# A change to a kernel

A Trainium2 kernel in raw Bass. Each change is traced through the code before it is run; then its result is given, and at the end why.

## The inputs

From the reference program:

~~~python
kernel_name = 'mk_early_fusion_embed_d1_tok_img512_r4_3cd7f2'
~~~

The reference program's inputs, by name, type and shape:

~~~text
x: float32 [8, 3, 224, 224]
x_txt: int32 [8, 512]
L0_tok_w: float32 [128, 768]
L0_tok_b: float32 [128]
L0_txt_w: float32 [50257, 128]
L0_attn_Wqkv: float32 [128, 384]
L0_attn_Wpos: float32 [128, 128]
L0_attn_u_bias: float32 [8, 16]
L0_attn_v_bias: float32 [8, 16]
L0_attn_Wproj: float32 [128, 128]
L0_attn_bproj: float32 [128]
L0_ffn_fc1_w: float32 [512, 128]
L0_ffn_fc1_b: float32 [512]
L0_ffn_fc2_w: float32 [64, 512]
L0_ffn_fc2_b: float32 [64]
~~~

## The kernel

This version passes the check below. Parts that the changes do not touch are left out, as marked.

~~~python
from contextlib import ExitStack
import concourse.bass as bass
from concourse import mybir
F32 = mybir.dt.float32
BF16 = mybir.dt.bfloat16
I32 = mybir.dt.int32
ALU = mybir.AluOpType
ACT = mybir.ActivationFunctionType
AXIS_X = mybir.AxisListType.X
BATCH = 8
CH = 128
HEADS = 8
DH = CH // HEADS
IMG = 196
TXT = 512
SEQ = IMG + TXT
TILES = 6
TP = SEQ // TILES
HALF = SEQ // 2
KP = 6
HID = 512
LOW = CH // 2
EPS = 1e-5
SCALE = DH**-0.5
GROUP = 4
ROWS = 120
STEPS = 6
SLOTS = 6
Q_RUNS = ((0, 3), (0, 2), (0, 1))
K_RUNS = ((0, 3), (1, 2), (2, 1))
RUNS = len(Q_RUNS)
Q_PLACE = (0, 1, 2)
K_PLACE = (2, 1, 0)
PLACES = (Q_PLACE, K_PLACE)
PACKED = SLOTS * DH
EXTRA = 3
VW = 32
UNITS = HEADS // GROUP
def rows_of(t):
    return min(ROWS, SEQ - t * ROWS)
class Tally:
    def __init__(self, sem, per, before=0):
        self.sem, self.per, self.before, self.n = sem, per, before, 0
    def start(self, it):
        self.base, self.n = it * self.per + self.before, 0
    def inc(self, instruction):
        instruction.then_inc(self.sem, 1)
        self.n += 1
        return self.base + self.n
    def close(self):
        assert self.n == self.per, (self.n, self.per)
def alone(eng):
    eng.nop(nofuse=True)
def tiles3(ap, width):
    return ap[:, :, 0:3 * width].rearrange("p a (b c) -> p a b c", b=3)
def spread(ap, n):
    return ap.unsqueeze(2).broadcast_to([ap.shape[0], ap.shape[1], n])
def spread_to(ap, shape, axis):
    return ap.unsqueeze(axis).broadcast_to(shape)
SIDE = {"emb": 1, "emb_turn": 2, "norm_turn": 2, "proj": 4, "v": 2, "heads": 3, "back": 2, "out": 2,
        "low": 1, "fc1": 4, "fc2": 1}
HALF_TILES = TILES // 2
CHUNKS = HID // 128
LOWS = TILES // 2
SPLITS = (0, 1)
SPLIT_Q, SPLIT_K = SPLITS
SLOTS_U = STEPS * GROUP
SLOTS_B = UNITS * SLOTS_U
HALF_Q = STEPS // 2 * ROWS
STEPS_B = UNITS * STEPS
THIRD = 2 * GROUP
THIRDS_U = SLOTS_U // THIRD
THIRDS_B = UNITS * THIRDS_U
LEAD = 20
LAG = 2
PV_FROM = 2
COLS = 2 * ROWS
PAIR = 2
RAW_RING = 4
PAIRS_B = SLOTS_B // PAIR
SHIFT_RING = 3
FIN_STEPS = 8
PRESETS = RAW_RING + 2 * UNITS
AT_PROJ = (0, 1, 2, 3)
AT_HEADS = (9, 10, 11)
AT_BACK = (13, 14)
AT_OUT = (16, 17)
AT_LOW = 27
AT_FC1 = (28, 30, 32, 33)
AT_EMB = (34, 35)
AT_EMB_TURN = (36, 37)
AT_FC2 = (38, 39, 40, 41, 42, 43)
AT_V = (44, 45)
AT_NORM_TURN = (46, 47)
AT_FIRST = (2, 5)
AT_REST = (3, 6)
AT_SECOND = (4, 7)
AT_LAST = (5, 8)
AT_FIN_MEAN, AT_FIN_SQUARE, AT_FIN_VAR, AT_FIN_LOW = 18, 20, 22, 25
AT_GELU = 34
AT_MEAN, AT_SQUARE, AT_VAR = 38, 40, 42
def count(b, per, n):
    value = b * per + n
    return None if isinstance(value, int) and value <= 0 else value
def exists(b, n=0, per=1):
    return not isinstance(b, int) or 0 <= b * per + n < BATCH * per
def layer(nc, io, out):
    dram = {name: nc.dram_tensor("scratch_" + name, shape, dt, kind="Internal").ap() for name, shape, dt in (
# ... lines 109 to 113 left out
    with ExitStack() as ctx:
        def sb(name, shape, dt=F32):
            return ctx.enter_context(nc.sbuf_tensor("s_" + name, shape, dt))
        def psum(name, shape, dt=F32):
            return ctx.enter_context(nc.psum_tensor(name, shape, dt))
        def sem(name):
            return ctx.enter_context(nc.semaphore(name))
        ident = sb("ident", [128, 128])
# ... lines 122 to 129 left out
        out_t = [sb(f"out_t{g}", [128, SEQ]) for g in range(UNITS)]
# ... lines 131 to 133 left out
        w_proj = sb("w_proj", [CH, CH])
        b_proj = sb("b_proj", [TP, CH])
        fc1_b = sb("fc1_b", [128, CHUNKS])
        fc2_t = sb("fc2_t", [128, CHUNKS, LOW])
        fc2_b = sb("fc2_b", [TP, LOW])
        w_up = sb("w_up", [LOW, HID])
# ... lines 140 to 159 left out
        heads_all = sb("heads", [128, TILES, CH])
        heads = heads_all[0:TP]
# ... lines 162 to 171 left out
        fin_total, fin_mean, fin_var, fin_rstd = (sb(f"fin_{x}", [TP, TILES]) for x in
                                                  ("total", "mean", "var", "rstd"))
        low = sb("low", [TP, LOWS, LOW])
        low_t = sb("low_t", [LOW, LOWS * TP])
        hidden = sb("hidden", [128, CHUNKS, LOWS * TP])
        flat = hidden[:].rearrange("p c n -> p (c n)")
        heads_n = flat[:, 0:SEQ].rearrange("p (j n) -> p j n", j=TILES)
        pairs = flat[0:TP, SEQ:SEQ + LOWS * CH].rearrange("p (s c) -> p s c", s=LOWS)
        delta = sb("delta", [TP, LOWS, LOW])
        ps_pos = psum("ps_pos", [128, 2, 512])
        ps_key = psum("ps_key", [128, 2, 512])
        ps_turn = psum("ps_turn", [128, 2, 512])
        ps_out = psum("ps_out", [128, 512])
        ps_side = psum("ps_side", [128, 512])
        def three(width):
            return ps_side[:, 0:3 * width].rearrange("p (b c) -> p b c", b=3)
        consts_in, finish_consts_in = sem("consts_in"), sem("finish_consts_in")
        pos_in = sem("pos_in")
        presets, half_set = sem("presets"), sem("half_set")
        patches_in, index_in, gathered = (sem(x) for x in ("patches_in", "index_in", "gathered"))
        q_in = [[sem(f"q_in{g}_{half}") for half in range(2)] for g in range(UNITS)]
        k_in = [sem(f"k_in{g}") for g in range(UNITS)]
        shifted_in = [sem(f"shifted_in{i}") for i in range(SHIFT_RING)]
        pos_stored, bias_stored, result_stored = sem("pos_stored"), sem("bias_stored"), sem("result_stored")
        parts_stored = [sem(f"parts_stored{i}") for i in range(2)]
# ... lines 197 to 199 left out
        key_scored = sem("key_scored")
        summed = sem("summed")
        lowered = sem("lowered")
        turned = sem("turned")
        expd = sem("expd")
        weighed = sem("weighed")
        out_read = sem("out_read")
        filled = {job: sem(f"filled_{job}") for job in SIDE}
        emptied = {job: sem(f"emptied_{job}") for job in SIDE}
        pos_projected, up_done, up_ok = (sem(x) for x in ("pos_projected", "up_done", "up_ok"))
# ... lines 210 to 219 left out
        biased, fin_step, fin_centered, fin_squared, fin_var_ok, fin_rstd_ok, fin_normed = (sem(x) for x in (
            "biased", "fin_step", "fin_centered", "fin_squared", "fin_var_ok", "fin_rstd_ok", "fin_normed"))
        var_step = sem("var_step")
        low_ok, both_ok, activated, result_ok = (sem(x) for x in (
            "low_ok", "both_ok", "activated", "result_ok"))
        def reached(job, b, i=0):
            return count(b, SIDE[job], i + 1)
        block = ctx.enter_context(nc.Block())
        @block.sync
        def _(sp):
            def load_pack(dst, src, runs, heads, at, arrived):
                rows = src.rearrange("s (d h) n -> (s d) h n", h=HEADS)
                s = 0
                for first, n in runs:
                    sp.dma_start(dst[s * DH:(s + n) * DH, :, at], rows[first * DH:(first + n) * DH, heads, at]
                                 ).then_inc(arrived, 16)
                    s += n
            def load_q(b, g, half):
                used_by = SLOTS_U * (g - UNITS) + SLOTS_U // 2 * (half + 1)
                if (used := count(b, SLOTS_B, used_by)) is not None:
                    sp.wait_ge(key_scored, used)
                    alone(sp)
                sp.wait_ge(parts_stored[SPLIT_Q], count(b, 16, 16))
                alone(sp)
                at = slice(0, HALF_Q) if half == 0 else slice(HALF_Q, SEQ)
                load_pack(q_pack[g], dram["qk"][b, SPLIT_Q], Q_RUNS, slice(g * GROUP, (g + 1) * GROUP), at,
                          q_in[g][half])
            def load_k(b, g):
                if (used := count(b, SLOTS_B, SLOTS_U * (g - 1))) is not None:
                    sp.wait_ge(key_scored, used)
                    alone(sp)
                sp.wait_ge(parts_stored[SPLIT_K], count(b, 16, 16))
                alone(sp)
                load_pack(k_pack[g], dram["qk"][b, SPLIT_K], K_RUNS, slice(g * GROUP, (g + 1) * GROUP), slice(0, SEQ),
                          k_in[g])
# ... lines 255 to 266 left out
            for dst, src in ((pe_t, io["pe_t"]), (w_pos, io["w_pos"]), (cols[:], io["cols"]),
                             (u_heads, io["u_heads"]), (v_heads, io["v_heads"]), (ident[:], io["ident"]),
                             (tok_w[:], io["tok_w"]), (w_qkv[:], io["w_qkv"])):
                sp.dma_start(dst, src).then_inc(consts_in, 16)
            for dst, src in ((fc1_t, io["fc1_t"]), (interp_t, io["interp_t"]), (w_proj[:], io["w_proj"]),
                             (fc1_b[:], io["fc1_b"]), (fc2_t[:], io["fc2_t"]),
                             (b_proj[:], io["b_proj"].partition_broadcast(TP)),
                             (fc2_b[:], io["fc2_b"].partition_broadcast(TP))):
                sp.dma_start(dst, src).then_inc(finish_consts_in, 16)
            sp.wait_ge(pos_stored, 16)
            load_pack(pos_pack, dram["pos"], K_RUNS, slice(0, HEADS), slice(0, SEQ), pos_in)
            sp.wait_ge(bias_parted, 2)
            sp.dma_start(dram["bias"].rearrange("s h n -> h s n"), bias_parts).then_inc(bias_stored, 16)
            sp.wait_ge(bias_stored, 16)
            sp.dma_start(pos_pack[PACKED:PACKED + EXTRA], dram["bias"]).then_inc(pos_in, 16)
            for half in range(2):
                load_q(0, 0, half)
# ... lines 284 to 288 left out
            def batch(b):
                for k in range(STEPS_B):
                    if exists(b, (k + SHIFT_RING - 1) // STEPS, UNITS):
                        load_shifted(b, k + SHIFT_RING - 1)
                    if k == 0 and not (isinstance(b, int) and b == 0):
                        load_q(b, 1, 1)
                    if k == 1:
                        load_k(b, 1)
                    if k == 3 and exists(b + 1):
                        load_q(b + 1, 0, 0)
                    if k == 6 and exists(b + 1):
                        load_q(b + 1, 0, 1)
                    if k == 7 and exists(b + 1):
                        load_k(b + 1, 0)
                    if k == 9 and exists(b + 1):
                        load_q(b + 1, 1, 0)
# ... lines 305 to 310 left out
        def _(pool):
            def gather(b):
                if (used := reached("emb", b - 1)) is not None:
                    pool.wait_ge(filled["emb"], used)
                alone(pool)
                pool.dma_start(patches[:], io["patches"][b]).then_inc(patches_in, 16)
# ... lines 317 to 330 left out
            def keep_h(b):
                pool.wait_ge(emptied["emb_turn"], reached("emb_turn", b, 1))
                if (used := count(b, 1, 0)) is not None:
                    pool.wait_ge(h_moved, used)
                alone(pool)
                pool.tensor_copy(h_next[:], h[:]).then_inc(h_kept, 1)
            def move_h(b):
                pool.wait_ge(h_kept, count(b, 1, 1))
                if (used := count(b, 1, 0)) is not None:
                    pool.wait_ge(biased, used)
                alone(pool)
                pool.tensor_copy(h_now[:], h_next[:]).then_inc(h_moved, 1)
            def inverse_root(b, src, ready, dst, done):
                pool.wait_ge(ready, count(b, 1, 1))
                pool.tensor_tensor(dst[:], src[:], minus_half[:], ALU.pow).then_inc(done, 1)
            def store_parts(b, t):
                pool.wait_ge(third_part, count(b, 2, 1 + t + 1))
                alone(pool)
                pool.dma_start(dram["qk"][b, t].rearrange("s c n -> c s n"), parts[t][:]
                               ).then_inc(parts_stored[t], 16)
            def spread_v(b, g):
                pool.wait_ge(emptied["v"], reached("v", b, 1))
                if (used := count(b, THIRDS_B, THIRDS_U * (g - 1))) is not None:
                    pool.wait_ge(weighed, used)
                alone(pool)
                pool.tensor_copy(v_ones[g][:, :, :, 0:DH],
                                 v_rows[:, :, g * GROUP * DH:(g + 1) * GROUP * DH]
                                 .rearrange("p j (h d) -> p j h d", h=GROUP)).then_inc(v_spread, 1)
            def add_bias(b):
                pool.wait_ge(h_moved, count(b, 1, 1))
                pool.tensor_tensor(fin_h[:], h_now[:], spread_to(b_proj[:], [TP, TILES, CH], 1),
                                   ALU.add).then_inc(biased, 1)
            def store_result(b):
                pool.wait_ge(result_ok, count(b, 1, 1))
                alone(pool)
                pool.dma_start(out[b].rearrange("(p j) c -> p j c", j=TILES), fin_h[:]
                               ).then_inc(result_stored, 16)
                pool.wait_ge(result_stored, count(b, 16, 16))
            def center(b):
                pool.wait_ge(mean_step, count(b, 2, 2))
                if (used := count(b, 1, -2)) is not None:
                    pool.wait_ge(low_ok, used)
                    pool.wait_ge(both_ok, used)
                pool.tensor_tensor(normed, h[:], spread(mean[:], CH), ALU.subtract).then_inc(centered_ok, 1)
            def normalize(b):
                inverse_root(b, var, var_ok, rstd, rstd_ok)
                pool.wait_ge(rstd_ok, count(b, 1, 1))
                pool.tensor_tensor(normed, normed, spread(rstd[:], CH), ALU.mult).then_inc(normed_ok, 1)
            def fin_center(b):
                pool.wait_ge(fin_step, count(b, FIN_STEPS, 5))
                pool.tensor_tensor(heads, fin_h[:], spread(fin_mean[:], CH), ALU.subtract
                                   ).then_inc(fin_centered, 1)
            def fin_normalize(b):
                inverse_root(b, fin_var, fin_var_ok, fin_rstd, fin_rstd_ok)
                pool.wait_ge(fin_rstd_ok, count(b, 1, 1))
                pool.tensor_tensor(normed, heads, spread(fin_rstd[:], CH), ALU.mult).then_inc(fin_normed, 1)
                pool.wait_ge(fin_normed, count(b, 1, 1))
                pool.tensor_tensor(fin_h[:], fin_h[:], normed, ALU.add).then_inc(both_ok, 1)
            pool.memset(minus_half[:], -0.5).then_inc(half_set, 1)
            gather(0)
# ... lines 391 to 407 left out
            def batch(b):
                before, next_, after = exists(b - 1), exists(b + 1), exists(b + 2)
                if before:
                    add_bias(b - 1)
                move_h(b)
                if next_:
                    keep_h(b + 1)
                if after:
                    gather(b + 2)
                if next_:
                    store_parts(b + 1, SPLIT_Q)
                spread_v(b, 1)
                if next_:
                    store_parts(b + 1, SPLIT_K)
                if before:
                    fin_center(b - 1)
                    fin_normalize(b - 1)
                if after:
                    center(b + 2)
                    normalize(b + 2)
                if before:
                    store_result(b - 1)
                if next_:
                    spread_v(b + 1, 0)
# ... lines 432 to 434 left out
            batch(BATCH - 2)
            batch(BATCH - 1)
            add_bias(BATCH - 1)
            fin_center(BATCH - 1)
            fin_normalize(BATCH - 1)
            store_result(BATCH - 1)
        @block.tensor
        def _(pe):
            side = {"emptied": None}
            def fill(job, b, i=0):
                if side["emptied"] is not None:
                    pe.wait_ge(*side["emptied"])
                side["emptied"] = (emptied[job], reached(job, b, i))
            def embed(b, half):
                if half == 0:
                    fill("emb", b)
                    pe.wait_ge(patches_in, count(b, 16, 16))
                for c in range(half * KP // 2, (half + 1) * KP // 2):
                    last = pe.matmul(ps_side[:, 0:IMG], tok_w[:, c, :], patches[:, c, :],
                                     start=(c == 0), stop=(c == KP - 1))
                if half == 1:
                    last.then_inc(filled["emb"], 1)
            def turn_embedding(b, a):
                fill("emb_turn", b, a)
                pe.wait_ge(emptied["emb"], reached("emb", b))
                alone(pe)
                for i in range(3):
                    j = 3 * a + i
                    n = (IMG - j + TILES - 1) // TILES
                    last = pe.transpose(three(CH)[0:n, i, :], emb_t[:, j:IMG:TILES], ident[:])
                last.then_inc(filled["emb_turn"], 1)
            def turn_normed(b, a):
                fill("norm_turn", b, a)
                pe.wait_ge(normed_ok, count(b, 1, 1))
                for i in range(3):
                    last = pe.transpose(three(TP)[:, i, :], normed[:, 3 * a + i, :], ident[0:TP, 0:TP])
                last.then_inc(filled["norm_turn"], 1)
            def project(b, i):
                fill("proj", b, i)
                pe.wait_ge(emptied["norm_turn"], reached("norm_turn", b, 1))
                m, a = i // 2, i % 2
                pe.matmul(ps_side[:, 0:HALF], w_qkv[:, m * CH:(m + 1) * CH],
                          normed_t[:, a * HALF:(a + 1) * HALF], start=True, stop=True).then_inc(filled["proj"], 1)
            def project_v(b, a):
                fill("v", b, a)
                pe.wait_ge(emptied["norm_turn"], reached("norm_turn", b, 1))
                for i in range(3):
                    last = pe.matmul(three(CH)[0:TP, i, :], normed_t[:, 3 * a + i:SEQ:TILES],
                                     w_qkv[:, 2 * CH:3 * CH], start=True, stop=True)
                last.then_inc(filled["v"], 1)
            def turn_heads(b, c):
                fill("heads", b, c)
                pe.wait_ge(out_read, count(b, THIRDS_B, THIRDS_B))
                for i in range(2):
                    for g in range(UNITS):
                        at = (i * UNITS + g) * 128
                        last = pe.transpose(ps_side[0:TP, at:at + 128], out_t[g][:, 2 * c + i:SEQ:TILES], ident[:])
                last.then_inc(filled["heads"], 1)
            def turn_back(b, a):
                fill("back", b, a)
                pe.wait_ge(emptied["heads"], reached("heads", b, 2))
                for i in range(3):
                    last = pe.transpose(three(TP)[:, i, :], heads[:, 3 * a + i, :], ident[0:TP, 0:TP])
                last.then_inc(filled["back"], 1)
            def project_out(b, a):
                fill("out", b, a)
                pe.wait_ge(emptied["back"], reached("back", b, 1))
                for i in range(3):
                    last = pe.matmul(three(CH)[0:TP, i, :], heads_n[:, 3 * a + i, :], w_proj[:],
                                     start=True, stop=True)
                last.then_inc(filled["out"], 1)
            def turn_low(b):
                fill("low", b)
                pe.wait_ge(low_ok, count(b, 1, 1))
                alone(pe)
                for s in range(LOWS):
                    last = pe.transpose(ps_side[0:LOW, s * TP:(s + 1) * TP], low[:, s, :], ident[0:TP, 0:TP])
                last.then_inc(filled["low"], 1)
            def widen(b, c):
                fill("fc1", b, c)
                pe.wait_ge(emptied["low"], reached("low", b))
                pe.matmul(ps_side[:, 0:LOWS * TP], w_up[:, c * 128:(c + 1) * 128], low_t[:],
                          start=True, stop=True).then_inc(filled["fc1"], 1)
            def narrow(b, i):
                s, half = i // 2, i % 2
                if i == 0:
                    fill("fc2", b)
                    pe.wait_ge(activated, count(b, 1, 1))
                for c in range(half * CHUNKS // 2, (half + 1) * CHUNKS // 2):
                    last = pe.matmul(ps_side[0:TP, s * LOW:(s + 1) * LOW], hidden[:, c, s * TP:(s + 1) * TP],
                                     fc2_t[:, c, :], start=(c == 0), stop=(c == CHUNKS - 1))
                if i == 2 * LOWS - 1:
                    last.then_inc(filled["fc2"], 1)
            def score_positions(b, n):
                g, t, hh = n // SLOTS_U % UNITS, n // GROUP % STEPS, n % GROUP
                if t in (0, STEPS // 2) and hh == 0:
                    pe.wait_ge(q_in[g][t // (STEPS // 2)], count(b, 16 * RUNS, 16 * RUNS * (n // SLOTS_B + 1)))
                if (used := count(b, SLOTS_B, n)) is not None:
                    pe.wait_ge(pos_read, used)
                rows = rows_of(t)
                for a in range(2):
                    last = pe.matmul(ps_pos[0:rows, a, 0:HALF], q_pack[g][:, hh, t * ROWS:t * ROWS + rows],
                                     pos_pack[:, g * GROUP + hh, a * HALF:(a + 1) * HALF], start=True, stop=True)
                last.then_inc(pos_scored, 1)
            def score_keys(b, n):
# ... lines 540 to 542 left out
                if (used := count(b, SLOTS_B, n)) is not None:
                    pe.wait_ge(summed, used)
                rows = rows_of(t)
                for a in range(2):
# ... lines 547 to 549 left out
            def turn(b, n):
                t, hh = n // GROUP % STEPS, n % GROUP
                rows = rows_of(t)
                pe.wait_ge(lowered, count(b, SLOTS_B, n + 1))
                if (used := count(b, SLOTS_B, n)) is not None:
                    pe.wait_ge(expd, used)
# ... lines 556 to 560 left out
            def weigh(b, m, j):
                u = m // THIRDS_U
                cols_ = rows_of(m * 2 % STEPS) + rows_of(m * 2 % STEPS + 1)
                if j == 0:
                    pe.wait_ge(expd, count(b, SLOTS_B, THIRD * (m + 1)))
                    if (used := count(b, THIRDS_B, m)) is not None:
                        pe.wait_ge(out_read, used)
# ... lines 568 to 573 left out
            def tail(b, n):
                if exists(b, n - LAG, SLOTS_B):
                    turn(b, n - LAG)
                j = n % THIRD - PV_FROM
                if 0 <= j < TILES and exists(b, n - THIRD, SLOTS_B):
                    weigh(b, n // THIRD - 1, j)
# ... lines 580 to 603 left out
            def batch(b):
                for n in range(SLOTS_B):
                    if exists(b, n + LEAD, SLOTS_B):
                        score_positions(b, n + LEAD)
                    score_keys(b, n)
                    tail(b, n)
                    side_jobs(b, n)
# ... lines 611 to 625 left out
            pe.wait_ge(finish_consts_in, 16 * 7)
            pe.matmul(ps_key[0:LOW, 0, :], interp_t, fc1_t, start=True, stop=True).then_inc(up_done, 1)
            for a in range(2):
                turn_normed(0, a)
# ... lines 630 to 645 left out
            with pe.Fori(1, BATCH - 2) as b:
                side["emptied"] = (emptied["norm_turn"], reached("norm_turn", b + 1, 1))
                batch(b)
            side["emptied"] = (emptied["norm_turn"], reached("norm_turn", BATCH - 1, 1))
            batch(BATCH - 2)
            batch(BATCH - 1)
            last_b = BATCH - 1
            for n in range(SLOTS_B, SLOTS_B + THIRD):
                tail(last_b, n)
            for c in range(3):
                turn_heads(last_b, c)
            for a in range(2):
                turn_back(last_b, a)
            for a in range(2):
                project_out(last_b, a)
            turn_low(last_b)
            for c in range(CHUNKS):
                widen(last_b, c)
            for i in range(2 * LOWS):
                narrow(last_b, i)
        @block.scalar
        def _(act):
            def bias_embedding(b):
                act.wait_ge(filled["emb"], reached("emb", b))
                if (used := reached("emb_turn", b - 1, 1)) is not None:
                    act.wait_ge(filled["emb_turn"], used)
                act.activation(emb_t[:], ps_side[:, 0:IMG], ACT.Identity,
                               bias=cols[:, 0:1]).then_inc(emptied["emb"], 1)
            def square(b):
                act.wait_ge(centered_ok, count(b, 1, 1))
                act.activation(squares, normed, ACT.Square).then_inc(squared, 1)
            def take_normed(b, a):
                act.wait_ge(filled["norm_turn"], reached("norm_turn", b, a))
                if (used := count(b, 4, 0)) is not None:
                    act.wait_ge(filled["proj"], used)
                if (used := count(b, 2, 0)) is not None:
                    act.wait_ge(filled["v"], used)
                act.activation(normed_t[:].rearrange("c (p a b) -> c a b p", a=2, b=3)[:, a], three(TP),
                               ACT.Copy).then_inc(emptied["norm_turn"], 1)
            def take_projection(b, i):
                act.wait_ge(filled["proj"], reached("proj", b, i))
                if i == 0:
                    act.wait_ge(filled["norm_turn"], reached("norm_turn", b, 1))
                m, a = i // 2, i % 2
                act.activation((q_x, k_x)[m][:, a * HALF:(a + 1) * HALF], ps_side[:, 0:HALF],
                               ACT.Copy).then_inc(emptied["proj"], 1)
            def first(b, t):
                if (used := count(b, 16, 0)) is not None:
                    act.wait_ge(parts_stored[t], used)
                if t == SPLIT_K:
                    act.wait_ge(pos_stored, 16)
                act.wait_ge(emptied["proj"], reached("proj", b, (1, 3)[t]))
                act.activation(parts[t][:, PLACES[t][0], :], (q_x, k_x)[t], ACT.Identity, bias=(cols[:, 1:2], 0.0)[t]
                               ).then_inc(first_part, 1)
            def second(b, t):
                act.wait_ge(rest_ok, count(b, 2, 1 + t + 1))
                act.activation(parts[t][:, PLACES[t][1], :], rest, ACT.Copy).then_inc(second_part, 1)
            def take_v(b, a):
                act.wait_ge(filled["v"], reached("v", b, a))
                if (used := count(b, UNITS, 0)) is not None:
                    act.wait_ge(v_spread, used)
                act.activation(v_rows[:, 3 * a:3 * a + 3, :], three(CH)[0:TP], ACT.Copy
                               ).then_inc(emptied["v"], 1)
            def take_back(b, a):
                act.wait_ge(filled["back"], reached("back", b, a))
                act.activation(heads_n[:, 3 * a:3 * a + 3, :], three(TP), ACT.Copy).then_inc(emptied["back"], 1)
            def fin_square(b):
                act.wait_ge(fin_centered, count(b, 1, 1))
                if exists(b + 2):
                    act.wait_ge(rest_ok, count(b, 2, 1 + 5))
                act.activation(normed, heads, ACT.Square).then_inc(fin_squared, 1)
            def take_low(b):
                act.wait_ge(filled["low"], reached("low", b))
                act.activation(low_t[:], ps_side[0:LOW, 0:LOWS * TP], ACT.Copy).then_inc(emptied["low"], 1)
            def gelu(b):
                act.wait_ge(emptied["fc1"], reached("fc1", b, 3))
                act.activation(hidden[:], hidden[:], ACT.Gelu).then_inc(activated, 1)
            def read_positions(b, n):
                w, t, hh = n // PAIR, n // GROUP % STEPS, n % PAIR
                if hh == 0:
                    if (used := count(b, 16 * PAIRS_B // RAW_RING, 16 * (w // RAW_RING))) is not None:
                        act.wait_ge(raw_stored[w % RAW_RING], used)
                act.wait_ge(pos_scored, count(b, SLOTS_B, n + 1))
                rows = rows_of(t)
                act.activation(raw[w % RAW_RING][0:rows, hh, 1:SEQ + 1].rearrange("p (a n) -> p a n", a=2),
                               ps_pos[0:rows, :, 0:HALF], ACT.Copy).then_inc(pos_read, 1)
            def store_raw(b, w):
                g, t, half = w // (2 * STEPS) % UNITS, w // 2 % STEPS, w % 2
                rows = dram["raw"][g].rearrange("h (n w) -> n h w", w=SEQ + 1)[t * ROWS:t * ROWS + rows_of(t)]
                act.wait_ge(pos_read, count(b, SLOTS_B, PAIR * (w + 1)))
                alone(act)
                act.dma_start(rows[:, PAIR * half:PAIR * (half + 1)], raw[w % RAW_RING][0:rows_of(t)]
                              ).then_inc(raw_stored[w % RAW_RING], 16)
            def exponentials(b, n):
                m, t, hh = n // THIRD, n // GROUP % STEPS, n % GROUP
                rows = rows_of(t)
                act.wait_ge(turned, count(b, SLOTS_B, n + 1))
                if n % THIRD == 0:
                    if (used := count(b, THIRDS_B, m - 1)) is not None:
                        act.wait_ge(weighed, used)
                at = t % 2 * ROWS
                act.activation(probs_t[m % 2][0:TP, hh, :, at:at + rows].rearrange("p (a b) n -> p a b n", a=2),
                               tiles3(ps_turn, ROWS)[0:TP, :, :, 0:rows], ACT.Exp, scale=SCALE).then_inc(expd, 1)
            def read_out(b, m):
                g, k = m // THIRDS_U % UNITS, m * 2 % STEPS
                cols_ = rows_of(k) + rows_of(k + 1)
                act.wait_ge(weighed, count(b, THIRDS_B, m + 1))
                if k == 0:
                    if (used := count(b, 3, 3 * (m // THIRDS_B))) is not None:
                        act.wait_ge(filled["heads"], used)
                act.activation(out_t[g][:, k * ROWS:k * ROWS + cols_], ps_out[:, 0:cols_],
                               ACT.Copy).then_inc(out_read, 1)
            def tail(b, n):
                if exists(b, n - LAG, SLOTS_B):
                    exponentials(b, n - LAG)
                if n % THIRD == 0 and exists(b, n - 2 * THIRD, SLOTS_B):
                    read_out(b, n // THIRD - 2)
# ... lines 763 to 786 left out
            def batch(b):
                for n in range(SLOTS_B):
                    if exists(b, n + LEAD, SLOTS_B):
                        read_positions(b, n + LEAD)
                    tail(b, n)
                    if n % PAIR == PAIR - 1 and exists(b, n + LEAD, SLOTS_B):
                        store_raw(b, (n + LEAD) // PAIR)
                    side_jobs(b, n)
# ... lines 795 to 797 left out
            act.activation(parts[1][:, K_PLACE[0], :].rearrange("c (a n) -> c a n", a=2), ps_pos[:, :, 0:HALF],
                           ACT.Copy)
            act.activation(pos_x, ps_pos[:, :, 0:HALF], ACT.Copy).then_inc(first_part, 1)
            bias_embedding(0)
            act.wait_ge(rest_ok, 1)
            act.activation(parts[1][:, K_PLACE[1], :], pos_rest, ACT.Copy).then_inc(second_part, 1)
            act.wait_ge(bias_made, 1)
            act.activation(bias_x.rearrange("c (a n) -> c a n", a=2), ps_turn[0:HEADS, :, 0:HALF], ACT.Copy)
            act.activation(bias_parts[:, 0, :].rearrange("c (a n) -> c a n", a=2), ps_turn[0:HEADS, :, 0:HALF],
                           ACT.Copy).then_inc(bias_parted, 1)
            square(0)
            act.wait_ge(up_done, 1)
            act.activation(w_up[:], ps_key[0:LOW, 0, :], ACT.Copy, scale=0.5).then_inc(up_ok, 1)
            for a in range(2):
                take_normed(0, a)
# ... lines 813 to 832 left out
            batch(0)
            with act.Fori(1, BATCH - 2) as b:
                batch(b)
            batch(BATCH - 2)
            batch(BATCH - 1)
            last_b = BATCH - 1
            for n in range(SLOTS_B, SLOTS_B + THIRD + 1):
                tail(last_b, n)
            for a in range(2):
                take_back(last_b, a)
            fin_square(last_b)
            take_low(last_b)
            gelu(last_b)
        @block.vector
        def _(dve):
            means = Tally(mean_step, 2)
            fin = Tally(fin_step, FIN_STEPS)
            def place_embedding(b, a):
                dve.wait_ge(gathered, count(b, 16 * TILES, 16 * TILES))
                dve.wait_ge(filled["emb_turn"], reached("emb_turn", b, a))
                whole = IMG // TILES
                if a == 0:
                    last = dve.tensor_copy(h[0:whole + 1, 0:3, :], three(CH)[0:whole + 1])
                else:
                    dve.tensor_copy(h[0:whole, 3:6, :], three(CH)[0:whole])
                    rest_tiles = IMG % TILES - 3
                    last = dve.tensor_copy(h[whole:whole + 1, 3:3 + rest_tiles, :],
                                           three(CH)[whole:whole + 1, 0:rest_tiles])
                last.then_inc(emptied["emb_turn"], 1)
            def means_of(b):
                means.start(b)
                dve.wait_ge(emptied["emb_turn"], reached("emb_turn", b, 1))
                m = means.inc(dve.reduce_sum(total[:], h[:], AXIS_X))
                dve.wait_ge(mean_step, m)
                means.inc(dve.tensor_scalar(mean[:], total[:], 1.0 / CH, None, ALU.mult))
                means.close()
            def variance(b):
                dve.wait_ge(squared, count(b, 1, 1))
                dve.reduce_sum(total[:], squares, AXIS_X).then_inc(var_step, 1)
                dve.wait_ge(var_step, count(b, 1, 1))
                dve.tensor_scalar(var[:], total[:], 1.0 / CH, EPS, ALU.mult, ALU.add).then_inc(var_ok, 1)
            def take_rest(b, t):
                dve.wait_ge(first_part, count(b, 2, 1 + t + 1))
                dve.wait_ge(third_part, count(b, 2, 1 + t))
                if t == SPLIT_K:
                    ins = dve.tensor_tensor(rest, k_x, parts[t][:, PLACES[t][0], :], ALU.subtract)
                else:
                    ins = dve.scalar_tensor_tensor(out=rest, in0=q_x, scalar=cols[:, 1:2], in1=parts[t][:, PLACES[t][0], :],
                                                   op0=ALU.add, op1=ALU.subtract)
                ins.then_inc(rest_ok, 1)
            def third(b, t):
                dve.wait_ge(second_part, count(b, 2, 1 + t + 1))
                dve.tensor_tensor(parts[t][:, PLACES[t][2], :], rest, parts[t][:, PLACES[t][1], :], ALU.subtract
                                  ).then_inc(third_part, 1)
            def divide_heads(b, c):
                if c == 0:
                    fin.start(b)
                    if exists(b + 2):
                        dve.wait_ge(rest_ok, count(b, 2, 1 + 6))
                dve.wait_ge(filled["heads"], reached("heads", b, c))
                src = ps_side[0:TP].rearrange("p (x w) -> p x w", w=VW)
                m = fin.inc(dve.reciprocal(inv[:], src[:, :, DH]))
                dve.wait_ge(fin_step, m)
                dve.tensor_tensor(heads[:, 2 * c:2 * c + 2, :].rearrange("p j (x d) -> p (j x) d", d=DH),
                                  src[:, :, 0:DH], spread(inv[:], DH), ALU.mult).then_inc(emptied["heads"], 1)
            def add_projection(b, a):
                dve.wait_ge(biased, count(b, 1, 1))
                dve.wait_ge(filled["out"], reached("out", b, a))
                dve.tensor_tensor(fin_h[:, 3 * a:3 * a + 3, :], fin_h[:, 3 * a:3 * a + 3, :],
                                  three(CH)[0:TP], ALU.add).then_inc(emptied["out"], 1)
            def fin_means(b):
                dve.wait_ge(emptied["out"], reached("out", b, 1))
                m = fin.inc(dve.reduce_sum(fin_total[:], fin_h[:], AXIS_X))
                dve.wait_ge(fin_step, m)
                fin.inc(dve.tensor_scalar(fin_mean[:], fin_total[:], 1.0 / CH, None, ALU.mult))
            def fin_variance(b):
                dve.wait_ge(fin_squared, count(b, 1, 1))
                m = fin.inc(dve.reduce_sum(fin_total[:], normed, AXIS_X))
                dve.wait_ge(fin_step, m)
                dve.tensor_scalar(fin_var[:], fin_total[:], 1.0 / CH, EPS, ALU.mult, ALU.add
                                  ).then_inc(fin_var_ok, 1)
            def low_band(b):
                dve.wait_ge(fin_normed, count(b, 1, 1))
                y = normed.rearrange("p (s r) c -> p s r c", r=2)
                m = fin.inc(dve.tensor_tensor(pairs, y[:, :, 0, :], y[:, :, 1, :], ALU.add))
                dve.wait_ge(fin_step, m)
                z = pairs.rearrange("p s (c e) -> p s c e", e=2)
                dve.tensor_tensor(low[:], z[:, :, :, 0], z[:, :, :, 1], ALU.add).then_inc(low_ok, 1)
            def take_fc1(b, c):
                dve.wait_ge(filled["fc1"], reached("fc1", b, c))
                dve.tensor_scalar(hidden[:, c, :], ps_side[:, 0:LOWS * TP], fc1_b[:, c:c + 1], None,
                                  ALU.add).then_inc(emptied["fc1"], 1)
            def result(b):
                dve.wait_ge(filled["fc2"], reached("fc2", b))
                dve.tensor_tensor(delta[:], ps_side[0:TP, 0:LOWS * LOW].rearrange("p (s c) -> p s c", s=LOWS),
                                  spread_to(fc2_b[:], [TP, LOWS, LOW], 1), ALU.add).then_inc(emptied["fc2"], 1)
                dve.wait_ge(emptied["fc2"], reached("fc2", b))
                dve.wait_ge(low_ok, count(b, 1, 1))
                m = fin.inc(dve.scalar_tensor_tensor(out=delta[:], in0=low[:], scalar=-0.5, in1=delta[:],
                                                     op0=ALU.mult, op1=ALU.add))
                dve.wait_ge(fin_step, m)
                dve.wait_ge(both_ok, count(b, 1, 1))
                for r in range(2):
                    quads = fin_h[:].rearrange("p (s r) c -> p s r c", r=2)[:, :, r, :].rearrange(
                        "p s (c e) -> p s c e", e=2)
                    change = delta[:].unsqueeze(3).broadcast_to([TP, LOWS, LOW, 2])
                    last = dve.scalar_tensor_tensor(out=quads, in0=change, scalar=0.5, in1=quads,
                                                    op0=ALU.mult, op1=ALU.add)
                last.then_inc(result_ok, 1)
                fin.close()
            def sum_and_lower(b, n):
                k, t, hh = n // GROUP, n // GROUP % STEPS, n % GROUP
                rows, tile = rows_of(t), shifted[k % SHIFT_RING]
                if hh == 0:
                    dve.wait_ge(shifted_in[k % SHIFT_RING],
                                count(b, 16 * STEPS_B // SHIFT_RING, 16 * (k // SHIFT_RING + 1)))
                dve.wait_ge(key_scored, count(b, SLOTS_B, n + 1))
                alone(dve)
                both = tile[0:rows, hh, :].rearrange("p (a n) -> p a n", a=2)
                dve.tensor_tensor_reduce(out=both, in0=ps_key[0:rows, :, 0:HALF], in1=both, scale=1.0,
                                         scalar=-3.0e38, op0=ALU.add, op1=ALU.max,
                                         accum_out=top[0:rows, hh:hh + 1]).then_inc(summed, 1)
                dve.wait_ge(summed, count(b, SLOTS_B, n + 1))
                dve.tensor_scalar(tile[0:rows, hh, :], tile[0:rows, hh, :], top[0:rows, hh:hh + 1], None,
                                  ALU.subtract).then_inc(lowered, 1)
# ... lines 958 to 983 left out
            def batch(b):
                for n in range(SLOTS_B):
                    sum_and_lower(b, n)
                    side_jobs(b, n)
# ... lines 988 to 1013 left out
            means_of(1)
            variance(1)
            batch(0)
            with dve.Fori(1, BATCH - 2) as b:
                batch(b)
            batch(BATCH - 2)
            batch(BATCH - 1)
            last_b = BATCH - 1
            for c in range(3):
                divide_heads(last_b, c)
            for a in range(2):
                add_projection(last_b, a)
            fin_means(last_b)
            fin_variance(last_b)
            low_band(last_b)
            for c in range(CHUNKS):
                take_fc1(last_b, c)
            result(last_b)
def position_table(np):
    pos = np.arange(SEQ, dtype=np.float32)[:, None]
    div = np.exp(np.arange(0, CH, 2, dtype=np.float32) * (-np.log(np.float32(10000.0)) / np.float32(CH)))
    ang = pos * div
    return np.stack([np.sin(ang), np.cos(ang)], axis=-1).reshape(SEQ, CH).T
def interpolation(np):
    pos = np.linspace(0.0, 1.0, CH, dtype=np.float32) * np.float32(LOW - 1)
    i0 = np.clip(np.floor(pos).astype(np.int32), 0, LOW - 2)
    w = pos - i0.astype(np.float32)
    m = np.zeros((CH, LOW), np.float32)
    m[np.arange(CH), i0] = np.float32(1.0) - w
    m[np.arange(CH), i0 + 1] += w
    return m
def by_head(np, bias):
    columns = np.zeros((DH, HEADS, HEADS), np.float32)
    for head in range(HEADS):
        columns[:, head, head] = np.asarray(bias)[head]
    return columns.reshape(CH, HEADS)
def channel_first(np, a):
    a = np.asarray(a)
    return a.reshape(*a.shape[:-1], HEADS, DH).swapaxes(-1, -2).reshape(a.shape)
def kernel(**inputs):
# ... lines 1054 to 1087 left out
    io = {name: nc.dram_tensor(name, a.shape, mybir.dt.from_np(a.dtype), kind="ExternalInput").ap()
          for name, a in arrays.items()}
    out = nc.dram_tensor("out", (BATCH, SEQ, CH), F32, kind="ExternalOutput").ap()
# ... lines 1091 to 1093 left out
~~~

## The check

Each version is built for the chip and then run in the instruction-level simulator with its race detector on. The run must end, and the outputs must be finite and agree with the reference within bounds. A version can fail by a data race, a semaphore race, a deadlock, NaN or inf, wrong values, a read of memory that it has not written, or a refusal by the build. The simulator fills memory that was never written with NaN and refuses most reads of bytes that still belong to an earlier tile. The race detector takes semaphore waits and drains, with what follows from them, as order. Queue order serves between TensorE's matmuls and transposes, except in the row-tile case below; on another engine it does not order a compute instruction's write after an earlier compute instruction's read, whatever the distance. It also counts as data races, when nothing orders them, two engines on one PSUM bank and 32-partition quadrant, reads included; two matmuls from different row tiles of one tiling mode into one bank and quadrant; and two Pool instructions in which different Q7 cores both read or both write the same 16 partitions, the cores being counted from each operand's start partition. A wait on an engine's compute instruction covers its earlier compute instructions. Most reads of SBUF or PSUM bytes last written under another tensor's name are refused, padding included.

## Change 1, to the kernel above

~~~diff
--- before.py
+++ after.py
@@ -183,8 +183,11 @@
         ps_turn = psum("ps_turn", [128, 2, 512])
         ps_out = psum("ps_out", [128, 512])
         ps_side = psum("ps_side", [128, 512])
-        def three(width):
-            return ps_side[:, 0:3 * width].rearrange("p (b c) -> p b c", b=3)
+        free = [ps_pos[:, 0], ps_pos[:, 1], ps_key[:, 0], ps_key[:, 1]]
+        free_fc2 = [ps_side[:], ps_turn[:, 0], ps_turn[:, 1]]
+        def three(width, bank=None):
+            bank = ps_side[:] if bank is None else bank
+            return bank[:, 0:3 * width].rearrange("p (b c) -> p b c", b=3)
         consts_in, finish_consts_in = sem("consts_in"), sem("finish_consts_in")
         pos_in = sem("pos_in")
         presets, half_set = sem("presets"), sem("half_set")
@@ -441,10 +444,13 @@
         @block.tensor
         def _(pe):
             side = {"emptied": None}
-            def fill(job, b, i=0):
+            def fill(job, b, i=0, bank=None):
+                if bank is not None:
+                    return bank
                 if side["emptied"] is not None:
                     pe.wait_ge(*side["emptied"])
                 side["emptied"] = (emptied[job], reached(job, b, i))
+                return ps_side[:]
             def embed(b, half):
                 if half == 0:
                     fill("emb", b)
@@ -482,38 +488,38 @@
                     last = pe.matmul(three(CH)[0:TP, i, :], normed_t[:, 3 * a + i:SEQ:TILES],
                                      w_qkv[:, 2 * CH:3 * CH], start=True, stop=True)
                 last.then_inc(filled["v"], 1)
-            def turn_heads(b, c):
-                fill("heads", b, c)
+            def turn_heads(b, c, bank=None):
+                bank = fill("heads", b, c, bank)
                 pe.wait_ge(out_read, count(b, THIRDS_B, THIRDS_B))
                 for i in range(2):
                     for g in range(UNITS):
                         at = (i * UNITS + g) * 128
-                        last = pe.transpose(ps_side[0:TP, at:at + 128], out_t[g][:, 2 * c + i:SEQ:TILES], ident[:])
+                        last = pe.transpose(bank[0:TP, at:at + 128], out_t[g][:, 2 * c + i:SEQ:TILES], ident[:])
                 last.then_inc(filled["heads"], 1)
-            def turn_back(b, a):
-                fill("back", b, a)
+            def turn_back(b, a, bank=None):
+                bank = fill("back", b, a, bank)
                 pe.wait_ge(emptied["heads"], reached("heads", b, 2))
                 for i in range(3):
-                    last = pe.transpose(three(TP)[:, i, :], heads[:, 3 * a + i, :], ident[0:TP, 0:TP])
+                    last = pe.transpose(three(TP, bank)[:, i, :], heads[:, 3 * a + i, :], ident[0:TP, 0:TP])
                 last.then_inc(filled["back"], 1)
-            def project_out(b, a):
-                fill("out", b, a)
+            def project_out(b, a, bank=None):
+                bank = fill("out", b, a, bank)
                 pe.wait_ge(emptied["back"], reached("back", b, 1))
                 for i in range(3):
-                    last = pe.matmul(three(CH)[0:TP, i, :], heads_n[:, 3 * a + i, :], w_proj[:],
+                    last = pe.matmul(three(CH, bank)[0:TP, i, :], heads_n[:, 3 * a + i, :], w_proj[:],
                                      start=True, stop=True)
                 last.then_inc(filled["out"], 1)
-            def turn_low(b):
-                fill("low", b)
+            def turn_low(b, bank=None):
+                bank = fill("low", b, 0, bank)
                 pe.wait_ge(low_ok, count(b, 1, 1))
                 alone(pe)
                 for s in range(LOWS):
-                    last = pe.transpose(ps_side[0:LOW, s * TP:(s + 1) * TP], low[:, s, :], ident[0:TP, 0:TP])
+                    last = pe.transpose(bank[0:LOW, s * TP:(s + 1) * TP], low[:, s, :], ident[0:TP, 0:TP])
                 last.then_inc(filled["low"], 1)
-            def widen(b, c):
-                fill("fc1", b, c)
+            def widen(b, c, bank=None):
+                bank = fill("fc1", b, c, bank)
                 pe.wait_ge(emptied["low"], reached("low", b))
-                pe.matmul(ps_side[:, 0:LOWS * TP], w_up[:, c * 128:(c + 1) * 128], low_t[:],
+                pe.matmul(bank[:, 0:LOWS * TP], w_up[:, c * 128:(c + 1) * 128], low_t[:],
                           start=True, stop=True).then_inc(filled["fc1"], 1)
             def narrow(b, i):
                 s, half = i // 2, i % 2
@@ -652,17 +658,22 @@
             last_b = BATCH - 1
             for n in range(SLOTS_B, SLOTS_B + THIRD):
                 tail(last_b, n)
+            pe.wait_ge(summed, BATCH * SLOTS_B)
             for c in range(3):
-                turn_heads(last_b, c)
-            for a in range(2):
-                turn_back(last_b, a)
-            for a in range(2):
-                project_out(last_b, a)
-            turn_low(last_b)
+                turn_heads(last_b, c, free[c])
+            for a in range(2):
+                turn_back(last_b, a, free[(3, 0)[a]])
+            for a in range(2):
+                project_out(last_b, a, free[1 + a])
+            turn_low(last_b, free[3])
             for c in range(CHUNKS):
-                widen(last_b, c)
-            for i in range(2 * LOWS):
-                narrow(last_b, i)
+                widen(last_b, c, free[c])
+            for c in range(CHUNKS):
+                pe.wait_ge(activated, last_b + c + 1)
+                for s in range(LOWS):
+                    last = pe.matmul(free_fc2[s][0:TP, 0:LOW], hidden[:, c, s * TP:(s + 1) * TP],
+                                     fc2_t[:, c, :], start=(c == 0), stop=(c == CHUNKS - 1))
+            last.then_inc(filled["fc2"], 1)
         @block.scalar
         def _(act):
             def bias_embedding(b):
@@ -706,17 +717,18 @@
                     act.wait_ge(v_spread, used)
                 act.activation(v_rows[:, 3 * a:3 * a + 3, :], three(CH)[0:TP], ACT.Copy
                                ).then_inc(emptied["v"], 1)
-            def take_back(b, a):
+            def take_back(b, a, bank=None):
                 act.wait_ge(filled["back"], reached("back", b, a))
-                act.activation(heads_n[:, 3 * a:3 * a + 3, :], three(TP), ACT.Copy).then_inc(emptied["back"], 1)
+                act.activation(heads_n[:, 3 * a:3 * a + 3, :], three(TP, bank), ACT.Copy
+                               ).then_inc(emptied["back"], 1)
             def fin_square(b):
                 act.wait_ge(fin_centered, count(b, 1, 1))
                 if exists(b + 2):
                     act.wait_ge(rest_ok, count(b, 2, 1 + 5))
                 act.activation(normed, heads, ACT.Square).then_inc(fin_squared, 1)
-            def take_low(b):
+            def take_low(b, bank=ps_side):
                 act.wait_ge(filled["low"], reached("low", b))
-                act.activation(low_t[:], ps_side[0:LOW, 0:LOWS * TP], ACT.Copy).then_inc(emptied["low"], 1)
+                act.activation(low_t[:], bank[0:LOW, 0:LOWS * TP], ACT.Copy).then_inc(emptied["low"], 1)
             def gelu(b):
                 act.wait_ge(emptied["fc1"], reached("fc1", b, 3))
                 act.activation(hidden[:], hidden[:], ACT.Gelu).then_inc(activated, 1)
@@ -839,10 +851,13 @@
             for n in range(SLOTS_B, SLOTS_B + THIRD + 1):
                 tail(last_b, n)
             for a in range(2):
-                take_back(last_b, a)
+                take_back(last_b, a, free[(3, 0)[a]])
             fin_square(last_b)
-            take_low(last_b)
-            gelu(last_b)
+            take_low(last_b, free[3])
+            for c in range(CHUNKS):
+                act.wait_ge(filled["fc1"], reached("fc1", last_b, c))
+                act.activation(hidden[:, c, :], free[c][:, 0:LOWS * TP], ACT.Gelu,
+                               bias=fc1_b[:, c:c + 1]).then_inc(activated, 1)
         @block.vector
         def _(dve):
             means = Tally(mean_step, 2)
@@ -884,22 +899,24 @@
                 dve.wait_ge(second_part, count(b, 2, 1 + t + 1))
                 dve.tensor_tensor(parts[t][:, PLACES[t][2], :], rest, parts[t][:, PLACES[t][1], :], ALU.subtract
                                   ).then_inc(third_part, 1)
-            def divide_heads(b, c):
+            def divide_heads(b, c, bank=ps_side):
                 if c == 0:
                     fin.start(b)
                     if exists(b + 2):
                         dve.wait_ge(rest_ok, count(b, 2, 1 + 6))
+                if c > 0:
+                    dve.wait_ge(emptied["heads"], reached("heads", b, c - 1))
                 dve.wait_ge(filled["heads"], reached("heads", b, c))
-                src = ps_side[0:TP].rearrange("p (x w) -> p x w", w=VW)
+                src = bank[0:TP].rearrange("p (x w) -> p x w", w=VW)
                 m = fin.inc(dve.reciprocal(inv[:], src[:, :, DH]))
                 dve.wait_ge(fin_step, m)
                 dve.tensor_tensor(heads[:, 2 * c:2 * c + 2, :].rearrange("p j (x d) -> p (j x) d", d=DH),
                                   src[:, :, 0:DH], spread(inv[:], DH), ALU.mult).then_inc(emptied["heads"], 1)
-            def add_projection(b, a):
+            def add_projection(b, a, bank=None):
                 dve.wait_ge(biased, count(b, 1, 1))
                 dve.wait_ge(filled["out"], reached("out", b, a))
                 dve.tensor_tensor(fin_h[:, 3 * a:3 * a + 3, :], fin_h[:, 3 * a:3 * a + 3, :],
-                                  three(CH)[0:TP], ALU.add).then_inc(emptied["out"], 1)
+                                  three(CH, bank)[0:TP], ALU.add).then_inc(emptied["out"], 1)
             def fin_means(b):
                 dve.wait_ge(emptied["out"], reached("out", b, 1))
                 m = fin.inc(dve.reduce_sum(fin_total[:], fin_h[:], AXIS_X))
@@ -922,10 +939,15 @@
                 dve.wait_ge(filled["fc1"], reached("fc1", b, c))
                 dve.tensor_scalar(hidden[:, c, :], ps_side[:, 0:LOWS * TP], fc1_b[:, c:c + 1], None,
                                   ALU.add).then_inc(emptied["fc1"], 1)
-            def result(b):
+            def result(b, banks=None):
                 dve.wait_ge(filled["fc2"], reached("fc2", b))
-                dve.tensor_tensor(delta[:], ps_side[0:TP, 0:LOWS * LOW].rearrange("p (s c) -> p s c", s=LOWS),
-                                  spread_to(fc2_b[:], [TP, LOWS, LOW], 1), ALU.add).then_inc(emptied["fc2"], 1)
+                if banks is None:
+                    last = dve.tensor_tensor(delta[:], ps_side[0:TP, 0:LOWS * LOW].rearrange(
+                        "p (s c) -> p s c", s=LOWS), spread_to(fc2_b[:], [TP, LOWS, LOW], 1), ALU.add)
+                else:
+                    for s in range(LOWS):
+                        last = dve.tensor_tensor(delta[:, s, :], banks[s][0:TP, 0:LOW], fc2_b[:], ALU.add)
+                last.then_inc(emptied["fc2"], 1)
                 dve.wait_ge(emptied["fc2"], reached("fc2", b))
                 dve.wait_ge(low_ok, count(b, 1, 1))
                 m = fin.inc(dve.scalar_tensor_tensor(out=delta[:], in0=low[:], scalar=-0.5, in1=delta[:],
@@ -1020,15 +1042,13 @@
             batch(BATCH - 1)
             last_b = BATCH - 1
             for c in range(3):
-                divide_heads(last_b, c)
-            for a in range(2):
-                add_projection(last_b, a)
+                divide_heads(last_b, c, free[c])
+            for a in range(2):
+                add_projection(last_b, a, free[1 + a])
             fin_means(last_b)
             fin_variance(last_b)
             low_band(last_b)
-            for c in range(CHUNKS):
-                take_fc1(last_b, c)
-            result(last_b)
+            result(last_b, free_fc2)
 def position_table(np):
     pos = np.arange(SEQ, dtype=np.float32)[:, None]
     div = np.exp(np.arange(0, CH, 2, dtype=np.float32) * (-np.log(np.float32(10000.0)) / np.float32(CH)))
~~~

### Trace

1. The diff, hunk by hunk.
- `free` names four banks (`ps_pos` 0 and 1, `ps_key` 0 and 1). `free_fc2` names `ps_side` and both `ps_turn` banks. `three` takes a bank.
- `fill` returns a supplied bank without waiting or recording `emptied`.
- `turn_heads`, `turn_back`, `project_out`, `turn_low` and `widen` take banks.
- The PE tail adds a wait on `summed` and passes banks. FC2 runs chunk-outer with waits on `activated`.
- ACT: `take_back` and `take_low` take banks. The last batch's GELU becomes four PSUM reads with bias `fc1_b`, each incrementing `activated`.
- DVE: `divide_heads` takes a bank and waits on the previous `emptied["heads"]`. `add_projection` and `result` take banks. The last `take_fc1` calls go.

2. Bank geometry. A [128,2,512] fp32 tensor is 4096 bytes per partition, two 2 KiB banks. Three of these plus `ps_out` and `ps_side` make eight banks. Each `free` entry is thus one whole bank, 512 columns. Heads use 4*128 = 512 columns, `three(CH)` 384, `three(TP)` 354, `widen` 3*118 = 354. All fit.

3. Does the first borrowed write meet an old reader of `ps_key`? `pe.wait_ge(summed, BATCH * SLOTS_B)` waits for 8*48 = 384. `sum_and_lower` at b=7, n=47 itself waits for 7*48+48 = 384, so this is its last increment, made by the instruction that reads `ps_key`. DVE's reads of both banks are over.

4. Does it meet ACT still reading `ps_pos`? `score_positions` only waits up to `pos_read` 383, so the last read needs another line. In the PE tail, n=50 gives j=0 and `weigh(7, 5, 0)`, which waits for `expd` 7*48+8*6 = 384. ACT issues the last `read_positions` (slot 47) at n=27 of batch 7, long before that exponential, and a wait on an engine's compute instruction covers its earlier compute instructions. `turn_heads` then also waits for `out_read` 48. Nothing remains open on these banks.

5. Walk of reuse in the tail.
- Heads c=0,1,2 go to free 0,1,2. No reuse.
- `turn_back(0)` uses free 3, last read by DVE before `summed` 384. `turn_back(1)` uses free 0, read by `divide_heads(0)`. The preceding `emptied["heads"]` wait, 7*3+3 = 24, covers it.
- `project_out` uses free 1 and 2, whose DVE reads lie under the same wait of 24.
- `turn_low` uses free 3, read by `take_back(0)`. `project_out` waited for `emptied["back"]` 16.
- `widen(0)` uses free 0, read by `take_back(1)`, also under 16. `widen(1)` and `widen(2)` use free 1 and 2, read by `add_projection`. PE has waited for `low_ok` 8, a later DVE instruction. `widen(3)` uses free 3, read by `take_low`, and `emptied["low"]` 8 is waited.
The consumers name the same banks: `(3, 0)[a]`, `1 + a`, `free[3]`, `free[c]`.

6. Do two engines share a bank while overlapping? PE may write free 1 while DVE reads free 0, or free 3 while ACT applies GELU to free 0. The PSUM page of the Trainium skill forbids two engines on one bank and quadrant at once, but permits different banks. Each pair above is in different banks.

7. The lost `fill` wait guarded `ps_side`. Its next writer is the last FC2 matmul at s=0. Old readers are DVE (`result(6)` and others) and ACT copies. DVE's are earlier than `low_ok` 8; ACT's are earlier than the GELU behind `activated` 8. `ps_turn` was last read by the exponentials, likewise earlier on ACT. The removed wait is replaced by stronger ones.

8. Do the `activated` values fit? Batches 0 to 6 give one each, 7 in all. The last batch adds 8, 9, 10, 11. PE waits `last_b + c + 1` = 8, 9, 10, 11. `narrow(6)` waits for 7. All increments come from ACT in order, so no value can be met by a different source. `filled["fc1"]` waits are 29 to 32, one per `widen`.

9. Accumulation. For c=0 the three starts go to `ps_side`, `ps_turn` 0 and `ps_turn` 1; c=1 and 2 add; c=3 stops. Could one start clear another open group's bits? The PSUM page of the Trainium skill confines the clear to the output's own 2 KiB bank, and these are three banks. The increment sits on the matmul c=3, s=2, and covers the earlier ones. DVE waits for `filled["fc2"]` 8.

10. `hidden` aliases `heads_n` (flat 0 to 708) and `pairs` (708 to 1092). GELU c=0 and 1 overwrite 0 to 708; PE read `heads_n` in `project_out`, before the `widen` behind `filled["fc1"]` 29. Chunks 2 and 3 overwrite `pairs`, read by the DVE instruction that raises `low_ok`; PE waited for it before `turn_low`. Both overwrites are ordered transitively. FC2 reads chunk c only after its own GELU.

11. Is `fc1_b` new to ACT before its load? PE waits `finish_consts_in` 16*7 = 112, all seven loads, before raising `up_done`, and ACT waits for `up_done`. A [128,1] SBUF bias pointer and a PSUM source are legal for ScalarE. GELU of PSUM plus bias equals the former add then GELU; no scale changes.

12. `inv` is rewritten on each c. Formerly `fill` made PE wait for the earlier `emptied["heads"]`. Now heads 1 may be filled early, but DVE waits for reached("heads", 7, 0) = 22 before c=1 and 23 before c=2, so the tensor_tensor reading `inv` has ended. At c=0 the previous batch's reader is far behind DVE's waits on its own `fin_step`. In middle batches the added wait names a prior increment already issued, so it cannot block.

13. Other tallies. `fin_step` in the last batch: 3 heads, 2 means, 1 variance, 1 low band, 1 result = 8, so `fin.close()` holds. `emptied["fc1"]` no longer rises for batch 7, but its waiter on ACT, `gelu(last_b)`, is gone as well. `fill` no longer queues it either.

14. `result` with banks adds [118,64] PSUM slices to `fc2_b`, one PSUM input per instruction, into disjoint parts of `delta`. The wait on `emptied["fc2"]` 8 covers all three before the next use. The parts match the former layout.

15. Could a cycle form? PE's wait on `summed` 384 needs only scores already issued; `turn` needs `lowered` 384 anyway. Later waits follow the data forward. `side_jobs`, `load_shifted` and parts of the bodies of `turn` and `weigh` are left out; of `turn` and `weigh` the trace uses the printed waits.

16. Weighing. No fault appears. The riskiest accesses are the first write into `ps_pos`, closed by `pe.wait_ge(expd, ...)` in `weigh`, and the early-filled heads against `inv`, closed by the new wait in `divide_heads`. The forecast is a pass.

Verdict before the run: it passes the check (chance of passing: 88 in 100).

### Result

The version passed the check.

## Why change 1 passed

A near version failed with a data race:

~~~text
RaceCondition: Single-core race (core 0)
WRITE(s_inv) without proper synchronization with prior op READ(s_inv) which is DVE instruction #1404, but this WRITE is only synchronized with DVE instructions through #1403.
Prior Instruction I-8407 : DVE TensorTensor wait:S[fin_step]>=57 out=[dt.float32@s_heads_set:[[768, 118], [1, 256]]] in=[dt.float32@ps_pos_set:[[1024, 118], [32, 16], [1, 16]], dt.float32@s_inv_set:[[16, 118], [1, 16], [0, 16]]] op=AluOpType.mult  update:S[emptied_heads]++1
Current Instruction I-8409 : DVE Reciprocal wait:S[filled_heads]>=23 out=[dt.float32@s_inv_set:[[16, 118], [1, 16]]] in=[dt.float32@ps_pos_set+528:[[1024, 118], [32, 16]]]  update:S[fin_step]++1
~~~

From that version to this one:

~~~diff
--- before.py
+++ after.py
@@ -905,4 +905,6 @@
                     if exists(b + 2):
                         dve.wait_ge(rest_ok, count(b, 2, 1 + 6))
+                if c > 0:
+                    dve.wait_ge(emptied["heads"], reached("heads", b, c - 1))
                 dve.wait_ge(filled["heads"], reached("heads", b, c))
                 src = bank[0:TP].rearrange("p (x w) -> p x w", w=VW)
~~~

The place most easily broken is `inv`, which `divide_heads` rewrites on each pass. The old `fill` made PE wait for the previous `emptied["heads"]` before the next transposes, so `filled["heads"]` also told DVE that its own last read of `inv` had ended. With `free[c]` passed in, `fill` returns at once, and PE may raise `filled["heads"]` to 22, 23 and 24 without any `emptied["heads"]`.

The near version shows that loss. Its reciprocal I-8409 waits only for `filled[heads]>=23` and writes `s_inv`, while TensorTensor I-8407, which raises `emptied_heads`, reads it. The message says the write is synchronized only through DVE instruction #1403, and the read is #1404. The one differing place is `dve.wait_ge(emptied["heads"], reached("heads", b, c - 1))`. It demands 22 before c=1 and 23 before c=2. The deciding rule, that queue order on DVE does not order a write after an earlier read, comes from the statement of the check; the message applies it.

The borrowed banks hold by other waits: `summed` 384 for `ps_key`, `expd` 384 in `weigh` for `ps_pos`, then `emptied["heads"]` 24, `emptied["back"]` 16, `low_ok` 8 and `emptied["low"]` 8 for each reuse. The FC2 banks in `ps_side` and `ps_turn` hold by `low_ok` 8 and `activated` 8. Whether the near version would go wrong on a chip is not run.

The trace in hindsight. The forecast was right. Step 12 decided it: it saw that `fill` no longer carries the `emptied["heads"]` wait and closed `inv` with waits for 22 and 23. The wait for 22 orders the two instructions that the near version's message names, the read of `inv` at c=0 and its rewrite at c=1. Steps 3 to 5 closed the bank reuse. The pass settles, for the simulator, the doubts over the early `ps_pos` write, the three open FC2 groups and the overwriting of `heads_n` and `pairs`. Step 15 leaned on the printed waits of `turn` and `weigh`, whose bodies are partly left out.

To carry over. When a producer is given separate buffers and stops waiting for its consumer, check every scratch tile that the consumer reuses, since the removed wait may also have ordered the consumer's own write after its earlier read.
